# A change to a kernel

A Trainium2 kernel in raw Bass. Each change is traced through the code before it is run; then its result is given, and at the end why.

## The inputs

From the reference program:

~~~python
kernel_name = 'mk_flamingo_gated_d1_seqx_r8_3b777a'
~~~

The reference program's inputs, by name, type and shape:

~~~text
x: float32 [4, 256, 128]
ctx_2048: float32 [4, 256, 256]
mask_BxS2_fk1: float32 [4, 256]
g_xattn: float32 [1]
g_ffn: float32 [1]
L0_xattn_W_src: float32 [256, 256]
L0_xattn_b_src: float32 [256]
L0_xattn_W_tgt: float32 [128, 128]
L0_xattn_b_tgt: float32 [128]
L0_xattn_W_out: float32 [128, 256]
L0_xattn_b_out: float32 [128]
L0_ffn_router_w: float32 [128, 8]
L0_ffn_router_b: float32 [8]
L0_ffn_w1: float32 [8, 128, 1024]
L0_ffn_b1: float32 [8, 1024]
L0_ffn_w2: float32 [8, 512, 128]
L0_ffn_b2: float32 [8, 128]
~~~

## The kernel

This version passes the check below.

~~~python
import concourse.bass as bass
from concourse import mybir
from contextlib import ExitStack
B, S, D, F = 4, 256, 128, 256
H, HD = 8, 16
HP = 32
G, HG = 2, 4
P = 128
N = B * S
NT = N // P
E, HID = 8, 512
ROUTED = NT + E - 1
HC = HID // P
PAY = D + 1
EPS = 1e-5
MASKED = -2.0 ** 100
NOWHERE = 4 * N
A_ID, A_WK, A_BQK, A_MASK, A_GATES, A_END = 0, 128, 640, 644, 652, 654
B_WQ, B_RW, B_RB, B_TRI, B_THR, B_PRI, B_ROW, B_TILE, B_TROW = 0, 256, 264, 272, 400, 464, 472, 488, 608
B_END = 623
WARM_UP = 58
VPAD_SET, QBD_SET, FILL_SET = 5, 6, 8
C_WV, C_WOX, C_WOA, C_BV, C_BO, C_END = 0, 256, 384, 512, 640, 768
assert B_TROW + ROUTED == B_END
def build(nc, x, ctxT, mask_row, key_mask, query_mask, pack_a, pack_b, pack_c, w1, b1, w2, b2, out):
    f32, f32r, bf16, i32 = mybir.dt.float32, mybir.dt.float32r, mybir.dt.bfloat16, mybir.dt.int32
    ALU, ACT, AX = mybir.AluOpType, mybir.ActivationFunctionType, mybir.AxisListType
    ds = bass.ds
    slots = nc.dram_tensor("slots", (E * N + P, PAY), f32).ap()
    x1_dram = nc.dram_tensor("x1_dram", (N, D), f32).ap()
    with ExitStack() as ctx:
        def sb(name, shape, dt=f32):
            return ctx.enter_context(nc.sbuf_tensor(name, shape, dt))
        def sem(name):
            return ctx.enter_context(nc.semaphore(name))
        a_sb = sb("a_sb", [P, A_END])
        ident = a_sb[:, A_ID:A_ID + P]
        b_sb = sb("b_sb", [P, B_END])
        wq_sb = b_sb[:, B_WQ:B_WQ + G * P]
        rw_sb, rb_sb = b_sb[:, B_RW:B_RW + E], b_sb[:, B_RB:B_RB + E]
        c_sb = sb("c_sb", [P, C_END])
        wv_sb = c_sb[:, C_WV:C_WV + 2 * D].rearrange("p (f d) -> p f d", f=2)
        wox_sb, woa_sb = c_sb[:, C_WOX:C_WOX + D], c_sb[:, C_WOA:C_WOA + D]
        bv_sb, bo_sb = c_sb[:, C_BV:C_BV + D], c_sb[:, C_BO:C_BO + D]
        maskcol_sb = sb("maskcol_sb", [P, NT])
        tg = sb("tg", [P, 2])
        warm = sb("warm", [1, 2])
        w1_sb = sb("w1_sb", [P, E * 2 * HID])
        w2_sb = sb("w2_sb", [P, E * HC * D])
        b2_sb = sb("b2_sb", [P, E * D])
        tri_bf = sb("tri_bf", [P, P], bf16)
        ones_bf = sb("ones_bf", [P, P], bf16)
        ones_f = sb("ones_f", [P, E])
        stats = sb("stats", [P, NT, 6])
        mv = sb("mv", [P, NT, 2])
        veps = sb("veps", [P, NT])
        rstd = sb("rstd", [P, NT])
        stats2 = sb("stats2", [P, NT, 6])
        mv2 = sb("mv2", [P, NT, 2])
        veps2 = sb("veps2", [P, NT])
        rstd2 = sb("rstd2", [P, NT])
        half_neg = sb("half_neg", [P, NT])
        xnT = sb("xnT", [P, N])
        k1 = sb("k1", [P, G, N])
        q1 = sb("q1", [P, G, N])
        k1r = sb("k1r", [P, G, N], f32r)
        q1r = sb("q1r", [P, G, N], f32r)
        vpad = sb("vpad", [P, NT, H, HP])
        negmax = sb("negmax", [P, 2, G, 2, P])
        q2 = sb("q2", [P, 2, G, S])
        x1 = sb("x1", [P, NT, D])
        qbd = sb("qbd", [P, 2, G, HG, S])
        probs = sb("probs", [P, G, 2, HG, S])
        o_sb = sb("o_sb", [P, G * S])
        rec = sb("rec", [P, 4, HG])
        attn = sb("attn", [P, 2, G, HG * HD])
        attnT = sb("attnT", [P, S])
        bot = sb("bot", [P, D])
        pay = sb("pay", [P, NT, PAY])
        xn2T = sb("xn2T", [P, S])
        xb = sb("xb", [P, NT, D])
        early = sb("early", [P, E * 2 * HID])
        b1_sb = early
        taken = [0]
        def carve(*shape):
            n = 1
            for d in shape:
                n *= d
            v = early[:, taken[0]:taken[0] + n]
            taken[0] += n
            return v.rearrange("p (a b) -> p a b", a=shape[0]) if len(shape) == 2 else v
        ctx_sb, maskkq, xn, x_sb = carve(2, N), carve(2, N), carve(NT, D), carve(NT, D)
        bmv = carve(NT, D)
        wk_sb = a_sb[:, A_WK:A_WK + 2 * G * P].rearrange("p (f o) -> p f o", f=2)
        bqk_sb = a_sb[:, A_BQK:A_BQK + 2 * G].rearrange("p (s g) -> p s g", s=2)
        assert taken[0] <= E * 2 * HID
        mask4, masked4 = [probs[0:HG, g, 0, :, :].rearrange("p j t -> p (j t)") for g in range(2)]
        gsb, asb = k1[:, 0, :].rearrange("p (a b) -> p a b", a=2), k1[:, 1, :].rearrange("p (a b) -> p a b", a=2)
        sg, u = q1[:, 0, :].rearrange("p (a b) -> p a b", a=2), q1[:, 1, :].rearrange("p (a b) -> p a b", a=2)
        gT = xb[:, :, :].rearrange("p t d -> p (t d)").rearrange("p (a b) -> p a b", a=2)
        lg = sb("lg", [P, 2, E])
        lmax = sb("lmax", [P, 2])
        hit = sb("hit", [P, 2, E])
        key = sb("key", [P, 2, E])
        kmax = sb("kmax", [P, 2])
        onehot = sb("onehot", [P, NT, E], bf16)
        before = sb("before", [P, NT + 1, E], bf16)
        over = sb("over", [P, E, E])
        ntile = sb("ntile", [P, E])
        ends = sb("ends", [P, E])
        place = sb("place", [P, 2, E])
        placed = sb("placed", [P, 2, E])
        posf = sb("posf", [P, 2])
        pos = sb("pos", [P, NT], i32)
        past = sb("past", [P, ROUTED, E])
        npast = sb("npast", [P, ROUTED])
        expert = sb("expert", [P, ROUTED], i32)
        skip = sb("skip", [P, E])
        skipped = sb("skipped", [P, ROUTED, E])
        rowsum = sb("rowsum", [P, ROUTED])
        rowplus = sb("rowplus", [P, ROUTED])
        first_row = sb("first_row", [P, ROUTED], i32)
        fill = sb("fill", [P, PAY])
        xs = sb("xs", [P, 2, PAY])
        ids = sb("ids", [P, ROUTED], i32)
        x1g = sb("x1g", [P, 2, D])
        xT = sb("xT", [P, 2, P])
        yb = sb("yb", [P, 2, D])
        res = sb("res", [P, 2, D])
        bank = [ctx.enter_context(nc.psum_tensor(f"bank{i}", [P, 512], f32)) for i in range(8)]
        x_in, mask_in, a_in, b_in, c_in = map(sem, "x_in mask_in a_in b_in c_in".split())
        w1_in, w2_in, b1_in = map(sem, "w1_in w2_in b1_in".split())
        pool_set, chain, bot_rdy, achain = map(sem, "pool_set dve_step bot_rdy act_step".split())
        masked_rdy, var_rdy, rstd_rdy, xn_rdy = map(sem, "masked_rdy var_rdy rstd_rdy xn_rdy".split())
        ctx_in, kmask_in, qmask_in, masked_in = [[sem(f"{name}{half}") for half in range(2)] for name in
                                                 "ctx_in kmask_in qmask_in masked_in".split()]
        xnT_ps, xnT_rdy, kq_ps, kq_rdy, kqr_rdy, v_ps, v_rdy, bmv_rdy, tg_rdy, xb_rdy = map(
            sem, "xnT_ps xnT_rdy kq_ps kq_rdy kqr_rdy v_ps v_rdy bmv_rdy tg_rdy xb_rdy".split())
        s1_ps, max_rdy, mt_ps, q2_rdy, qbd_rdy, s2_ps, exp_rdy, av_ps, o_rdy = map(
            sem, "s1_ps max_rdy mt_ps q2_rdy qbd_rdy s2_ps exp_rdy av_ps o_rdy".split())
        sum_ps, attn_rdy, proj_ps, var2_rdy, rstd2_rdy, xn2_rdy, xn2T_ps, xn2T_rdy, lg_ps, lg_rdy, hot_rdy = map(
            sem, "sum_ps attn_rdy proj_ps var2_rdy rstd2_rdy xn2_rdy xn2T_ps xn2T_rdy lg_ps lg_rdy hot_rdy".split())
        rank_ps, pos_rdy, expert_rdy, row_rdy, filled, id_rdy, sent, b2t_rdy, x1_rdy, x1_out, maskcol_rdy, col_rdy = map(
            sem, "rank_ps pos_rdy expert_rdy row_rdy filled id_rdy sent b2t_rdy x1_rdy x1_out maskcol_rdy col_rdy".split())
        oT_ps, norm_rdy, aT_ps = map(sem, "oT_ps norm_rdy aT_ps".split())
        ids_rdy, yb_rdy, x1g_clear = map(sem, "ids_rdy yb_rdy x1g_clear".split())
        x1g_in = [sem("x1g_in0"), sem("x1g_in1")]
        xs_in = [sem("xs_in0"), sem("xs_in1")]
        out_done = [sem("out_done0"), sem("out_done1")]
        xT_ps, xT_rdy, hg_ps, ha_ps, g_rdy, a_rdy, sg_rdy, u_rdy, gT_ps, gT_rdy, y_ps, fin_rdy = map(
            sem, "xT_ps xT_rdy hg_ps ha_ps g_rdy a_rdy sg_rdy u_rdy gT_ps gT_rdy y_ps fin_rdy".split())
        block = ctx.enter_context(nc.Block())
        STEPS = range(-2, ROUTED + 1)
        def is_tile(i):
            return 0 <= i < ROUTED
        def columns(half):
            return slice(half * 512, half * 512 + 512)
        @block.sync
        def _(sp):
            def load_context(half):
                sp.dma_start(ctx_sb[:, :, columns(half)],
                             ctxT.rearrange("(f p) t -> p f t", p=P)[:, :, columns(half)]).then_inc(ctx_in[half], 16)
            sp.dma_start(x_sb, x.rearrange("(t p) d -> p t d", p=P)).then_inc(x_in, 16)
            load_context(0)
            sp.wait_ge(kmask_in[0], 16)
            sp.dma_start(b_sb[:, :], pack_b).then_inc(b_in, 16)
            sp.dma_start(maskkq[:, 1, columns(0)], query_mask[:, columns(0)]).then_inc(qmask_in[0], 16)
            sp.dma_start(c_sb[:, :], pack_c).then_inc(c_in, 16)
            load_context(1)
            sp.dma_start(maskkq[:, 1, columns(1)], query_mask[:, columns(1)]).then_inc(qmask_in[1], 16)
            sp.wait_ge(masked_in[1], 16)
            sp.dma_start(w1_sb[:, :].rearrange("p (e f) -> p e f", e=E), w1.rearrange("e p f -> p e f")).then_inc(w1_in, 16)
            sp.dma_start(w2_sb[:, :].rearrange("p (e c d) -> p e c d", e=E, c=HC),
                         w2.rearrange("e (c p) d -> p e c d", p=P)).then_inc(w2_in, 16)
            sp.wait_ge(v_rdy, NT)
            sp.wait_ge(kq_rdy, 8)
            sp.wait_ge(xb_rdy, 1)
            sp.dma_start(b1_sb[:, :], b1.rearrange("e f -> (e f)").partition_broadcast(P)).then_inc(b1_in, 16)
            sp.dma_start(b2_sb[:, :], b2.rearrange("e f -> (e f)").partition_broadcast(P)).then_inc(b1_in, 16)
            for b in range(B):
                sp.wait_ge(x1_rdy, b + 1)
                sp.dma_start(x1_dram[b * S:(b + 1) * S, :].rearrange("(t p) d -> p t d", p=P),
                             x1[:, 2 * b:2 * b + 2, :]).then_inc(x1_out, 16)
            sp.wait_ge(row_rdy, 1)
            sp.wait_ge(sent, 16 * NT)
            def load(i):
                r = sp.value_load(first_row[0:1, ds(i, 1)], min_val=0, max_val=E * N)
                if i >= 2:
                    sp.wait_ge(xT_ps, i - 1)
                    sp.wait_ge(ids_rdy, i - 1)
                sp.dma_start(xs[:, i % 2, :], slots[ds(r, P), :]).then_inc(xs_in[i % 2], 16)
            for i in range(ROUTED):
                load(i)
            for par in range(2):
                sp.wait_ge(out_done[par], 16 * ((ROUTED + 1 - par) // 2))
        @block.gpsimd
        def _(pool):
            nc.gpsimd.memset(ones_bf[:, :], 1.0).then_inc(pool_set, 1)
            nc.gpsimd.memset(half_neg[:, :], -0.5).then_inc(pool_set, 1)
            nc.gpsimd.memset(negmax[:, :, :, :, :], 0.0).then_inc(pool_set, 1)
            nc.gpsimd.memset(vpad[:, :, :, HD:HD + 1], 1.0).then_inc(pool_set, 1)
            nc.gpsimd.memset(vpad[:, :, :, HD + 1:HP], 0.0).then_inc(pool_set, 1)
            pool.wait_ge(pool_set, 2)
            pool.wait_ge(var_rdy, 1)
            for t in (0, 4):
                nc.gpsimd.tensor_tensor(rstd[:, t:t + 4], veps[:, t:t + 4], half_neg[:, t:t + 4], ALU.pow).then_inc(rstd_rdy, 1)
            nc.gpsimd.memset(qbd[:, :, :, :, :], 0.0).then_inc(pool_set, 1)
            nc.gpsimd.memset(fill[:, 0:D], 0.0).then_inc(pool_set, 1)
            nc.gpsimd.iota(fill[:, D:PAY].bitcast(i32), pattern=[[0, 1]], base=NOWHERE,
                           channel_multiplier=0).then_inc(pool_set, 1)
            nc.gpsimd.iota(pay[:, :, D:PAY].bitcast(i32), pattern=[[P, NT], [0, 1]], base=0,
                           channel_multiplier=1).then_inc(id_rdy, 1)
            nc.gpsimd.memset(x1g[:, :, :], 0.0).then_inc(x1g_clear, 1)
            nc.gpsimd.memset(before[:, 0, :], 0.0).then_inc(pool_set, 1)
            nc.gpsimd.memset(ones_f[:, :], 1.0).then_inc(pool_set, 1)
            pool.wait_ge(a_in, 16)
            nc.gpsimd.tensor_copy(maskcol_sb[:, :], a_sb[:, A_MASK:A_MASK + NT]).then_inc(maskcol_rdy, 1)
            pool.wait_ge(c_in, 16)
            pool.wait_ge(maskcol_rdy, 1)
            nc.gpsimd.tensor_tensor(bmv, bv_sb.unsqueeze(1).broadcast_to([P, NT, D]),
                                    maskcol_sb[:, :].unsqueeze(2).broadcast_to([P, NT, D]), ALU.mult).then_inc(bmv_rdy, 1)
            pool.wait_ge(tg_rdy, 1)
            nc.gpsimd.tensor_scalar(bot[:, :], bo_sb, tg[:, 0:1], None, ALU.mult).then_inc(bot_rdy, 1)
            pool.wait_ge(bot_rdy, 1)
            pool.wait_ge(x_in, 16)
            nc.gpsimd.tensor_tensor(xb[:, :, :], x_sb, bot[:, :].unsqueeze(1).broadcast_to([P, NT, D]), ALU.add).then_inc(xb_rdy, 1)
            pool.wait_ge(pool_set, FILL_SET)
            pool.dma_start(slots.rearrange("(i p) d -> p i d", p=P),
                           fill[:, :].unsqueeze(1).broadcast_to([P, E * N // P + 1, PAY])).then_inc(filled, 16)
            pool.wait_ge(b_in, 16)
            nc.gpsimd.tensor_copy(tri_bf[:, :], b_sb[:, B_TRI:B_TRI + P]).then_inc(pool_set, 1)
            def scatter_rows(b):
                pool.wait_ge(pos_rdy, b + 1)
                for t in range(2 * b, 2 * b + 2):
                    pool.indirect_dma_start(out=slots, out_offset=bass.IndirectOffsetOnAxis(ap=pos[:, t:t + 1], axis=0),
                                            in_=pay[:, t, :], in_offset=None).then_inc(sent, 16)
            for b in range(B):
                if b >= 2:
                    scatter_rows(b - 2)
                pool.wait_ge(var2_rdy, b + 1)
                nc.gpsimd.tensor_tensor(rstd2[:, 2 * b:2 * b + 2], veps2[:, 2 * b:2 * b + 2], half_neg[:, 0:2],
                                        ALU.pow).then_inc(rstd2_rdy, 1)
                if b == 0:
                    pool.wait_ge(b1_in, 32)
                    nc.gpsimd.tensor_scalar(b2_sb[:, :], b2_sb[:, :], tg[:, 1:2], None, ALU.mult).then_inc(b2t_rdy, 1)
                    pool.wait_ge(filled, 16)
                    pool.wait_ge(id_rdy, 1)
            for b in range(B - 2, B):
                scatter_rows(b)
            pool.wait_ge(x1_out, 16 * B)
            pool.wait_ge(x1g_clear, 1)
            for s in STEPS:
                i = s - 1
                if is_tile(i):
                    pool.wait_ge(fin_rdy, i + 1)
                    pool.indirect_dma_start(out=out, out_offset=bass.IndirectOffsetOnAxis(ap=ids[:, i:i + 1], axis=0),
                                            in_=res[:, i % 2, :], in_offset=None, bounds_check=N - 1,
                                            oob_is_err=False).then_inc(out_done[i % 2], 16)
                i = s + 1
                if is_tile(i):
                    pool.wait_ge(ids_rdy, i + 1)
                    pool.indirect_dma_start(out=x1g[:, i % 2, :], out_offset=None, in_=x1_dram,
                                            in_offset=bass.IndirectOffsetOnAxis(ap=ids[:, i:i + 1], axis=0),
                                            bounds_check=N - 1, oob_is_err=False).then_inc(x1g_in[i % 2], 16)
        @block.scalar
        def _(act):
            act.dma_start(mask4[:, :], mask_row.partition_broadcast(HG)).then_inc(mask_in, 16)
            for half in range(2):
                act.dma_start(maskkq[:, 0, columns(half)], key_mask[:, columns(half)]).then_inc(kmask_in[half], 16)
                if half == 0:
                    act.dma_start(a_sb[:, :], pack_a).then_inc(a_in, 16)
                    act.wait_ge(masked_rdy, 1)
                act.wait_ge(kmask_in[half], 16)
                act.dma_start(maskkq[HD + 1::HP, 0, columns(half)], masked4[:, columns(half)]).then_inc(masked_in[half], 16)
            act.wait_ge(pool_set, 1)
            nc.scalar.activation(warm[:, 0:1], ones_bf[0:1, 0:1], ACT.Exp).then_inc(achain, 1)
            def copy_xnT(half):
                act.wait_ge(xnT_ps, half + 1)
                nc.scalar.activation(xnT[:, columns(half)], bank[XNT_BANK[half]][:, :], ACT.Copy).then_inc(xnT_rdy, 1)
            def round_blocks(first, last):
                for n in range(first, last):
                    side, g, half = BLOCKS[n]
                    src, dst = ((k1, k1r), (q1, q1r))[side]
                    act.wait_ge(kq_rdy, n + 1)
                    nc.scalar.activation(dst[:, g, columns(half)], src[:, g, columns(half)], ACT.Copy).then_inc(kqr_rdy, 1)
            copy_xnT(0)
            round_blocks(0, 4)
            copy_xnT(1)
            act.wait_ge(a_in, 16)
            nc.scalar.activation(tg[:, :], a_sb[:, A_GATES:A_GATES + 2], ACT.Tanh).then_inc(tg_rdy, 1)
            act.wait_ge(pool_set, QBD_SET)
            def spread_queries(b, heads):
                act.wait_ge(q2_rdy, b + 1)
                if b >= 2:
                    act.wait_ge(s2_ps, 8 * (b - 1))
                for j in heads:
                    nc.scalar.activation(qbd[HP * j:HP * (j + 1), b % 2, :, j, :], q2[HP * j:HP * (j + 1), b % 2, :, :],
                                         ACT.Copy).then_inc(qbd_rdy, 1)
            def exponentials(b, g, ns):
                if b >= 1:
                    act.wait_ge(av_ps, 2 * (b - 1) + g + 1)
                for n in ns:
                    st, hf = n // 2, n % 2
                    m = 8 * b + 4 * g + n
                    act.wait_ge(s2_ps, m + 1)
                    nc.scalar.activation(probs[:, g, st, 2 * hf:2 * hf + 2, :].rearrange("p j t -> p (j t)"),
                                         bank[4 + m % 2][:, :], ACT.Exp, scale=HD ** -0.5).then_inc(exp_rdy, 1)
            spread_queries(0, range(HG))
            round_blocks(4, 7)
            for b in range(B + 2):
                if b < B:
                    exponentials(b, 0, [0, 1])
                if b >= 2:
                    act.wait_ge(xn2T_ps, b - 1)
                    nc.scalar.activation(xn2T[:, :], bank[1][:, 0:S], ACT.Copy).then_inc(xn2T_rdy, 1)
                if b < B:
                    exponentials(b, 0, [2, 3])
                if b == 0:
                    round_blocks(7, 8)
                elif b + 1 < B:
                    spread_queries(b + 1, [0, 1])
                if b < B:
                    exponentials(b, 1, [0, 1])
                if b == 0:
                    spread_queries(1, [0, 1])
                if 1 <= b <= B:
                    act.wait_ge(aT_ps, b)
                    if b >= 2:
                        act.wait_ge(proj_ps, b - 1)
                    nc.scalar.activation(attnT[:, :], bank[7][:, 0:S], ACT.Copy).then_inc(attn_rdy, 1)
                if b < B:
                    exponentials(b, 1, [2, 3])
                if b + 1 < B:
                    spread_queries(b + 1, [2, 3])
                if b < B:
                    act.wait_ge(av_ps, 2 * b + 2)
                    if b >= 1:
                        act.wait_ge(oT_ps, b)
                    nc.scalar.activation(o_sb[:, :], bank[6][:, :], ACT.Copy).then_inc(o_rdy, 1)
                if b == B - 1:
                    nc.scalar.activation(warm[:, 1:2], ones_bf[0:1, 0:1], ACT.Sigmoid).then_inc(achain, 1)
            for s in STEPS:
                i = s + 2
                if is_tile(i):
                    act.wait_ge(xT_ps, i + 1)
                    if i >= 2:
                        act.wait_ge(ha_ps, i - 1)
                    nc.scalar.activation(xT[:, i % 2, :], bank[4][:, 0:P], ACT.Copy).then_inc(xT_rdy, 1)
                i = s + 1
                if is_tile(i):
                    act.wait_ge(g_rdy, i + 1)
                    if i >= 2:
                        act.wait_ge(u_rdy, i - 1)
                    nc.scalar.activation(sg[:, i % 2, :], gsb[:, i % 2, :], ACT.Sigmoid).then_inc(sg_rdy, 1)
                i = s
                if is_tile(i):
                    act.wait_ge(gT_ps, i + 1)
                    if i >= 2:
                        act.wait_ge(y_ps, i - 1)
                    nc.scalar.activation(gT[:, i % 2, :], bank[5][:, :], ACT.Copy).then_inc(gT_rdy, 1)
        @block.vector
        def _(dve):
            linked = [0]
            def link(ins):
                ins.then_inc(chain, 1)
                linked[0] += 1
                dve.wait_ge(chain, linked[0])
            dve.wait_ge(mask_in, 16)
            nc.vector.tensor_scalar(masked4[:, :], mask4[:, :], 0.0, MASKED, ALU.is_equal, ALU.mult).then_inc(masked_rdy, 1)
            dve.wait_ge(x_in, 16)
            for t in range(NT):
                last = nc.vector.bn_stats(stats[:, t, :], x_sb[:, t, :])
                if t < NT - 1:
                    last.then_inc(chain, 1)
                    linked[0] += 1
            link(last)
            for t in range(NT):
                last = nc.vector.bn_aggr(mv[:, t, :], stats[:, t, :])
            link(last)
            nc.vector.tensor_scalar(veps[:, :], mv[:, :, 1], EPS, None, ALU.add).then_inc(var_rdy, 1)
            def keys_queries(n):
                side, g, half = BLOCKS[n]
                cols = slice(half * 512, half * 512 + 512)
                dve.wait_ge(kq_ps, n + 1)
                dve.wait_ge((masked_in, qmask_in)[side][half], 16)
                nc.vector.scalar_tensor_tensor((k1, q1)[side][:, g, cols], bank[KQ_BANK[n]][:, :],
                                               bqk_sb[:, 1 - side, g:g + 1], maskkq[:, side, cols],
                                               ALU.add, ALU.mult).then_inc(kq_rdy, 1)
            def masked_values(half):
                dve.wait_ge(bmv_rdy, 1)
                dve.wait_ge(v_ps, half + 1)
                for t in range(4 * half, 4 * half + 4):
                    nc.vector.scalar_tensor_tensor(vpad[:, t, :, 0:HD],
                                                   bank[V_BANK[t // 4]][:, t % 4 * D:t % 4 * D + D].rearrange("p (h d) -> p h d", h=H),
                                                   maskcol_sb[:, t:t + 1], bmv[:, t, :].rearrange("p (h d) -> p h d", h=H),
                                                   ALU.mult, ALU.add).then_inc(v_rdy, 1)
            def maxima(b, g, heads=range(HG)):
                if b >= 2 and g == 0:
                    dve.wait_ge(mt_ps, b - 1)
                for j in heads:
                    dve.wait_ge(s1_ps, (2 * b + g) * HG + j + 1)
                    nc.vector.tensor_reduce(negmax[:, b % 2, g, :, HP * j + HD], bank[j][:, :].rearrange("p (t s) -> p t s", t=2),
                                            AX.X, ALU.max, negate=True).then_inc(max_rdy, 1)
            def shift_queries(b):
                dve.wait_ge(mt_ps, b + 1)
                if b >= 2:
                    dve.wait_ge(qbd_rdy, HG * (b - 1))
                nc.vector.tensor_tensor(q2[:, b % 2, :, :], q1[:, :, b * S:(b + 1) * S],
                                        bank[3][:, :].rearrange("p (g t) -> p g t", g=G), ALU.add).then_inc(q2_rdy, 1)
            def normalise(b):
                dve.wait_ge(oT_ps, b + 1)
                o = bank[7][:, :].rearrange("p (n j c) -> p n j c", n=4, j=HG)
                link(nc.vector.reciprocal(rec[:, :, :], o[:, :, :, HD]))
                if b >= 1:
                    dve.wait_ge(aT_ps, b)
                for g in range(G):
                    nc.vector.tensor_tensor(attn[:, :, g, :].rearrange("p t (j d) -> p t j d", j=HG),
                                            o[:, 2 * g:2 * g + 2, :, 0:HD],
                                            rec[:, 2 * g:2 * g + 2, :].unsqueeze(3).broadcast_to([P, 2, HG, HD]),
                                            ALU.mult).then_inc(norm_rdy, 1)
            def residual(b):
                dve.wait_ge(proj_ps, b + 1)
                dve.wait_ge(xb_rdy, 1)
                nc.vector.scalar_tensor_tensor(x1[:, 2 * b:2 * b + 2, :],
                                               bank[7][:, 0:2 * D].rearrange("p (t d) -> p t d", t=2), tg[:, 0:1],
                                               xb[:, 2 * b:2 * b + 2, :], ALU.mult, ALU.add).then_inc(x1_rdy, 1)
                dve.wait_ge(x1_rdy, b + 1)
                nc.vector.bn_stats(stats2[:, 2 * b, :], x1[:, 2 * b, :]).then_inc(chain, 1)
                linked[0] += 1
                link(nc.vector.bn_stats(stats2[:, 2 * b + 1, :], x1[:, 2 * b + 1, :]))
                nc.vector.bn_aggr(mv2[:, 2 * b, :], stats2[:, 2 * b, :])
                link(nc.vector.bn_aggr(mv2[:, 2 * b + 1, :], stats2[:, 2 * b + 1, :]))
                nc.vector.tensor_scalar(veps2[:, 2 * b:2 * b + 2], mv2[:, 2 * b:2 * b + 2, 1], EPS, None,
                                        ALU.add).then_inc(var2_rdy, 1)
            def second_norm(b):
                dve.wait_ge(rstd2_rdy, b + 1)
                for t in range(2 * b, 2 * b + 2):
                    nc.vector.tensor_scalar(pay[:, t, 0:D], x1[:, t, :], mv2[:, t, 0:1], rstd2[:, t:t + 1],
                                            ALU.subtract, ALU.mult).then_inc(xn2_rdy, 1)
            def route(b):
                dve.wait_ge(lg_ps, b + 1)
                nc.vector.tensor_tensor(lg[:, :, :], bank[2][:, 0:2 * E].rearrange("p (t e) -> p t e", t=2),
                                        rb_sb[:, :].unsqueeze(1).broadcast_to([P, 2, E]), ALU.add).then_inc(lg_rdy, 1)
                dve.wait_ge(lg_rdy, b + 1)
                link(nc.vector.tensor_reduce(lmax[:, :], lg[:, :, :], AX.X, ALU.max))
                link(nc.vector.tensor_tensor(hit[:, :, :], lg[:, :, :], lmax[:, :].unsqueeze(2).broadcast_to([P, 2, E]), ALU.is_equal))
                link(nc.vector.tensor_tensor(key[:, :, :], hit[:, :, :],
                                             b_sb[:, B_PRI:B_PRI + E].unsqueeze(1).broadcast_to([P, 2, E]), ALU.mult))
                link(nc.vector.tensor_reduce(kmax[:, :], key[:, :, :], AX.X, ALU.max))
                nc.vector.tensor_tensor(onehot[:, 2 * b:2 * b + 2, :], key[:, :, :],
                                        kmax[:, :].unsqueeze(2).broadcast_to([P, 2, E]), ALU.is_equal).then_inc(hot_rdy, 1)
            def places(b):
                dve.wait_ge(hot_rdy, b + 1)
                for t in range(2 * b, 2 * b + 2):
                    nc.vector.tensor_tensor(before[:, t + 1, :], before[:, t, :], onehot[:, t, :], ALU.add).then_inc(col_rdy, 1)
                    dve.wait_ge(col_rdy, t + 1)
                dve.wait_ge(rank_ps, b + 1)
                link(nc.vector.tensor_tensor(place[:, :, :], bank[2][:, 32:32 + 2 * E].rearrange("p (t e) -> p t e", t=2),
                                             b_sb[:, B_ROW:B_ROW + 2 * E].rearrange("p (t e) -> p t e", t=2), ALU.add))
                link(nc.vector.tensor_tensor(placed[:, :, :], place[:, :, :], onehot[:, 2 * b:2 * b + 2, :], ALU.mult))
                link(nc.vector.tensor_reduce(posf[:, :], placed[:, :, :], AX.X, ALU.add))
                nc.vector.tensor_copy(pos[:, 2 * b:2 * b + 2], posf[:, :]).then_inc(pos_rdy, 1)
            dve.wait_ge(a_in, 16)
            keys_queries(0)
            keys_queries(1)
            for t in range(NT):
                dve.wait_ge(rstd_rdy, t // 4 + 1)
                nc.vector.tensor_scalar(xn[:, t, :], x_sb[:, t, :], mv[:, t, 0:1], rstd[:, t:t + 1],
                                        ALU.subtract, ALU.mult).then_inc(xn_rdy, 1)
            keys_queries(2)
            keys_queries(3)
            dve.wait_ge(pool_set, VPAD_SET)
            maxima(0, 0)
            maxima(0, 1)
            shift_queries(0)
            for n in range(4, 7):
                keys_queries(n)
            masked_values(0)
            maxima(1, 0)
            keys_queries(7)
            maxima(1, 1)
            dve.wait_ge(b_in, 16)
            for b in range(B + 2):
                if b >= 2:
                    route(b - 2)
                if b + 1 < B:
                    shift_queries(b + 1)
                if 1 <= b <= B:
                    normalise(b - 1)
                if b >= 2:
                    places(b - 2)
                if b + 2 < B:
                    maxima(b + 2, 0)
                if b == 0:
                    masked_values(1)
                if 1 <= b <= B:
                    residual(b - 1)
                if b + 2 < B:
                    maxima(b + 2, 1, [0, 1])
                if 1 <= b <= B:
                    second_norm(b - 1)
                if b + 2 < B:
                    maxima(b + 2, 1, [2, 3])
            total = bank[0][:, 0:E]
            link(nc.vector.tensor_tensor(over[:, :, :], total.unsqueeze(2).broadcast_to([P, E, E]),
                                         b_sb[:, B_THR:B_THR + E * E].rearrange("p (e k) -> p e k", e=E), ALU.is_gt))
            link(nc.vector.tensor_reduce(ntile[:, :], over[:, :, :], AX.X, ALU.add))
            nc.vector.tensor_scalar(skip[:, :], ntile[:, :], -float(P), float(N), ALU.mult, ALU.add).then_inc(chain, 1)
            linked[0] += 1
            link(nc.vector.tensor_tensor_scan(ends[:, :], ones_f[:, :], ntile[:, :], 0.0, ALU.mult, ALU.add))
            link(nc.vector.tensor_tensor(past[:, :, :], ends[:, :].unsqueeze(1).broadcast_to([P, ROUTED, E]),
                                         b_sb[:, B_TILE:B_TROW].rearrange("p (i e) -> p i e", i=ROUTED), ALU.is_le))
            link(nc.vector.tensor_tensor(skipped[:, :, :], past[:, :, :], skip[:, :].unsqueeze(1).broadcast_to([P, ROUTED, E]),
                                         ALU.mult))
            link(nc.vector.tensor_reduce(rowsum[:, :], skipped[:, :, :], AX.X, ALU.add))
            link(nc.vector.tensor_tensor(rowplus[:, :], rowsum[:, :], b_sb[:, B_TROW:B_END], ALU.add))
            nc.vector.tensor_scalar(first_row[:, :], rowplus[:, :], float(E * N), None, ALU.min).then_inc(row_rdy, 1)
            link(nc.vector.tensor_reduce(npast[:, :], past[:, :, :], AX.X, ALU.add))
            nc.vector.tensor_scalar(expert[:, :], npast[:, :], float(E - 1), None, ALU.min).then_inc(expert_rdy, 1)
            dve.wait_ge(expert_rdy, 1)
            dve.wait_ge(b2t_rdy, 1)
            def dve_expert(i):
                return dve.value_load(expert[0:1, i:i + 1], min_val=0, max_val=E - 1)
            e = []
            for s in STEPS:
                i = s + 2
                if is_tile(i):
                    dve.wait_ge(xs_in[i % 2], 16 * (i // 2 + 1))
                    nc.vector.tensor_copy(ids[:, ds(i, 1)], xs[:, i % 2, D:PAY].bitcast(i32)).then_inc(ids_rdy, 1)
                i = s + 1
                if is_tile(i):
                    if i == 0:
                        dve.wait_ge(b1_in, 32)
                    if i == 0:
                        e.append(dve_expert(0))
                    dve.wait_ge(hg_ps, i + 1)
                    nc.vector.tensor_tensor(gsb[:, i % 2, :], bank[2 * (i % 2)][:, :],
                                            b1_sb[:, ds(e[i] * (2 * HID) + HID, HID)], ALU.add).then_inc(g_rdy, 1)
                    dve.wait_ge(ha_ps, i + 1)
                    nc.vector.tensor_tensor(asb[:, i % 2, :], bank[2 * (i % 2) + 1][:, :],
                                            b1_sb[:, ds(e[i] * (2 * HID), HID)], ALU.add).then_inc(a_rdy, 1)
                    if i + 1 < ROUTED:
                        e.append(dve_expert(i + 1))
                    dve.wait_ge(a_rdy, i + 1)
                    dve.wait_ge(sg_rdy, i + 1)
                    if i >= 2:
                        dve.wait_ge(gT_ps, i - 1)
                    nc.vector.tensor_tensor(u[:, i % 2, :], asb[:, i % 2, :], sg[:, i % 2, :], ALU.mult).then_inc(u_rdy, 1)
                i = s - 1
                if is_tile(i):
                    dve.wait_ge(y_ps, i + 1)
                    nc.vector.scalar_tensor_tensor(yb[:, i % 2, :], bank[6 + i % 2][:, 0:D], tg[:, 1:2],
                                                   b2_sb[:, ds(e[i] * D, D)], ALU.mult, ALU.add).then_inc(yb_rdy, 1)
                    dve.wait_ge(x1g_in[i % 2], 16 * (i // 2 + 1))
                    if i >= 2:
                        dve.wait_ge(out_done[i % 2], 16 * (i // 2))
                    dve.wait_ge(yb_rdy, i + 1)
                    nc.vector.tensor_tensor(res[:, i % 2, :], yb[:, i % 2, :], x1g[:, i % 2, :],
                                            ALU.add).then_inc(fin_rdy, 1)
        @block.tensor
        def _(pe):
            pe.wait_ge(pool_set, 1)
            for n in range(WARM_UP):
                nc.tensor.matmul(bank[0][:, 0:P], ones_bf[:, :], ones_bf[:, :], start=True, stop=True)
            def project(n):
                side, g, half = BLOCKS[n]
                cols = slice(half * 512, half * 512 + 512)
                if side == 0:
                    for f in range(2):
                        mm = nc.tensor.matmul(bank[KQ_BANK[n]][:, :], wk_sb[:, f, g * P:(g + 1) * P], ctx_sb[:, f, cols],
                                              start=f == 0, stop=f == 1)
                else:
                    mm = nc.tensor.matmul(bank[KQ_BANK[n]][:, :], wq_sb[:, g * P:(g + 1) * P], xnT[:, cols], start=True, stop=True)
                mm.then_inc(kq_ps, 1)
            def transpose_xn(half):
                for t in range(4 * half, 4 * half + 4):
                    pe.wait_ge(xn_rdy, t + 1)
                    mm = nc.tensor.transpose(bank[XNT_BANK[half]][:, t % 4 * P:t % 4 * P + P], xn[:, t, :], ident)
                mm.then_inc(xnT_ps, 1)
            def project_values(half):
                pe.wait_ge(kq_rdy, (3, 8)[half])
                for t in range(4 * half, 4 * half + 4):
                    for f in range(2):
                        mm = nc.tensor.matmul(bank[V_BANK[half]][:, t % 4 * D:t % 4 * D + D], ctx_sb[:, f, t * P:(t + 1) * P],
                                              wv_sb[:, f, :], start=f == 0, stop=f == 1)
                mm.then_inc(v_ps, 1)
            pe.wait_ge(a_in, 16)
            pe.wait_ge(ctx_in[0], 16)
            project(0)
            project(1)
            transpose_xn(0)
            pe.wait_ge(b_in, 16)
            pe.wait_ge(xnT_rdy, 1)
            project(2)
            project(3)
            pe.wait_ge(kq_rdy, 1)
            transpose_xn(1)
            def scores_for_max(b, groups=range(G)):
                for g in groups:
                    n = 2 * b + g
                    for tt in range(2):
                        for j in range(HG):
                            if tt == 0 and n >= 1:
                                pe.wait_ge(max_rdy, (n - 1) * HG + j + 1)
                            if tt == 0 and g == 0 and j == 2 and b >= 4:
                                pe.wait_ge(pos_rdy, b - 3)
                            if tt == 0 and g == 0 and j == 3 and b >= 1:
                                pe.wait_ge(q2_rdy, b)
                            q0 = b * S + tt * P
                            mm = nc.tensor.matmul(bank[j][:, tt * S:(tt + 1) * S], q1r[HP * j:HP * (j + 1), g, q0:q0 + P],
                                                  k1r[HP * j:HP * (j + 1), g, b * S:(b + 1) * S], start=True, stop=True)
                            if tt == 1:
                                mm.then_inc(s1_ps, 1)
            def transpose_max(b):
                pe.wait_ge(max_rdy, 2 * HG * (b + 1))
                for g in range(G):
                    for tt in range(2):
                        c = (2 * g + tt) * P
                        mm = nc.tensor.transpose(bank[3][:, c:c + P], negmax[:, b % 2, g, tt, :], ident)
                mm.then_inc(mt_ps, 1)
            def scores(b, g, ns):
                pe.wait_ge(qbd_rdy, HG * (b + 1))
                for n in ns:
                    st, hf = n // 2, n % 2
                    m = 8 * b + 4 * g + n
                    if m >= 2:
                        pe.wait_ge(exp_rdy, m - 1)
                    k0 = b * S + st * P
                    nc.tensor.matmul(bank[4 + m % 2][:, :], k1[:, g, k0:k0 + P],
                                     qbd[:, b % 2, g, 2 * hf:2 * hf + 2, :].rearrange("p j t -> p (j t)"),
                                     start=True, stop=True).then_inc(s2_ps, 1)
            def values(b, g):
                if g == 0 and b >= 1:
                    pe.wait_ge(o_rdy, b)
                for st in range(2):
                    pe.wait_ge(exp_rdy, 8 * b + 4 * g + 2 * st + 2)
                    for j in range(HG):
                        mm = nc.tensor.matmul(bank[6][HP * j:HP * (j + 1), g * S:(g + 1) * S], vpad[:, 2 * b + st, HG * g + j, :],
                                              probs[:, g, st, j, :], start=st == 0, stop=st == 1)
                mm.then_inc(av_ps, 1)
            def transpose_output(b):
                pe.wait_ge(o_rdy, b + 1)
                if b >= 1:
                    pe.wait_ge(x1_rdy, b)
                else:
                    pe.wait_ge(v_rdy, NT)
                for n in range(4):
                    mm = nc.tensor.transpose(bank[7][:, n * P:(n + 1) * P], o_sb[:, n * P:(n + 1) * P], ident)
                mm.then_inc(oT_ps, 1)
            def transpose_attention(b):
                pe.wait_ge(norm_rdy, 2 * (b + 1))
                for tt in range(2):
                    mm = nc.tensor.transpose(bank[7][:, tt * P:(tt + 1) * P], attn[:, tt, :, :].rearrange("p g c -> p (g c)"), ident)
                mm.then_inc(aT_ps, 1)
            def output_projection(b):
                pe.wait_ge(attn_rdy, b + 1)
                for tt in range(2):
                    t0 = b * S + tt * P
                    o = bank[7][:, tt * D:(tt + 1) * D]
                    nc.tensor.matmul(o, xnT[:, t0:t0 + P], wox_sb, start=True, stop=False)
                    mm = nc.tensor.matmul(o, attnT[:, tt * P:(tt + 1) * P], woa_sb, start=False, stop=True)
                mm.then_inc(proj_ps, 1)
            def transpose_norm(b):
                pe.wait_ge(xn2_rdy, 2 * (b + 1))
                pe.wait_ge(max_rdy, 2 * HG * min(b + 4, B))
                for tt in range(2):
                    mm = nc.tensor.transpose(bank[1][:, tt * P:tt * P + P], pay[:, 2 * b + tt, 0:D], ident)
                mm.then_inc(xn2T_ps, 1)
            def router(b):
                pe.wait_ge(xn2T_rdy, b + 1)
                for tt in range(2):
                    mm = nc.tensor.matmul(bank[2][:, tt * E:(tt + 1) * E], xn2T[:, tt * P:(tt + 1) * P], rw_sb,
                                          start=True, stop=True)
                mm.then_inc(lg_ps, 1)
            def ranks(b):
                pe.wait_ge(hot_rdy, b + 1)
                pe.wait_ge(pool_set, 11)
                r = bank[2][:, 32:32 + 2 * E].rearrange("p (t e) -> p t e", t=2)
                nc.tensor.matmul(r, tri_bf[:, :], onehot[:, 2 * b:2 * b + 2, :], start=True, stop=False)
                pe.wait_ge(col_rdy, 2 * b + 1)
                mm = nc.tensor.matmul(r, ones_bf[:, :], before[:, 2 * b:2 * b + 2, :], start=False, stop=True)
                if b == B - 1:
                    pe.wait_ge(col_rdy, NT)
                    mm = nc.tensor.matmul(bank[0][:, 0:E], ones_bf[:, :], before[:, NT, :], start=True, stop=True)
                mm.then_inc(rank_ps, 1)
            pe.wait_ge(kqr_rdy, 4)
            scores_for_max(0, [0])
            pe.wait_ge(ctx_in[1], 16)
            pe.wait_ge(kq_rdy, 2)
            project(4)
            scores_for_max(0, [1])
            pe.wait_ge(xnT_rdy, 2)
            project(5)
            pe.wait_ge(kq_rdy, 4)
            project(6)
            transpose_max(0)
            scores_for_max(1, [0])
            pe.wait_ge(c_in, 16)
            project_values(0)
            pe.wait_ge(kq_rdy, 6)
            for b in range(B + 2):
                if b < B:
                    scores(b, 0, [0, 1])
                if b >= 2:
                    transpose_norm(b - 2)
                if b < B:
                    scores(b, 0, [2])
                if b >= 2:
                    router(b - 2)
                if b < B:
                    scores(b, 0, [3])
                if b == 0:
                    pe.wait_ge(kq_rdy, 7)
                    project(7)
                    scores_for_max(1, [1])
                elif b + 1 < B:
                    transpose_max(b + 1)
                if 1 <= b <= B:
                    transpose_output(b - 1)
                if b < B:
                    pe.wait_ge(v_rdy, NT if b >= 2 else NT // 2)
                    values(b, 0)
                if b >= 2:
                    ranks(b - 2)
                if b < B:
                    scores(b, 1, [0, 1])
                if b == 0:
                    transpose_max(1)
                if 1 <= b <= B:
                    transpose_attention(b - 1)
                if b == 0:
                    pe.wait_ge(kqr_rdy, 8)
                if b + 2 < B:
                    scores_for_max(b + 2, [0])
                if b < B:
                    scores(b, 1, [2, 3])
                if b == 0:
                    project_values(1)
                if 1 <= b <= B:
                    output_projection(b - 1)
                if b < B:
                    values(b, 1)
                if b + 2 < B:
                    scores_for_max(b + 2, [1])
            def pe_expert(i):
                return pe.value_load(expert[0:1, i:i + 1], min_val=0, max_val=E - 1)
            e = []
            for s in STEPS:
                i = s + 2
                if is_tile(i):
                    pe.wait_ge(xs_in[i % 2], 16 * (i // 2 + 1))
                    if i >= 1:
                        pe.wait_ge(xT_rdy, i)
                    nc.tensor.transpose(bank[4][:, 0:P], xs[:, i % 2, 0:D], ident).then_inc(xT_ps, 1)
                i = s + 1
                if is_tile(i):
                    if i == 0:
                        pe.wait_ge(w1_in, 16)
                        pe.wait_ge(expert_rdy, 1)
                        e.append(pe_expert(0))
                    pe.wait_ge(xT_rdy, i + 1)
                    if i >= 2:
                        pe.wait_ge(a_rdy, i - 1)
                    nc.tensor.matmul(bank[2 * (i % 2)][:, :], xT[:, i % 2, :], w1_sb[:, ds(e[i] * (2 * HID) + HID, HID)],
                                     start=True, stop=True).then_inc(hg_ps, 1)
                    nc.tensor.matmul(bank[2 * (i % 2) + 1][:, :], xT[:, i % 2, :], w1_sb[:, ds(e[i] * (2 * HID), HID)],
                                     start=True, stop=True).then_inc(ha_ps, 1)
                    if i + 1 < ROUTED:
                        e.append(pe_expert(i + 1))
                i = s
                if is_tile(i):
                    pe.wait_ge(u_rdy, i + 1)
                    if i >= 1:
                        pe.wait_ge(gT_rdy, i)
                    for c in range(HC):
                        mm = nc.tensor.transpose(bank[5][:, c * P:(c + 1) * P], u[:, i % 2, c * P:(c + 1) * P], ident)
                    mm.then_inc(gT_ps, 1)
                i = s - 1
                if is_tile(i):
                    if i == 0:
                        pe.wait_ge(w2_in, 16)
                    pe.wait_ge(gT_rdy, i + 1)
                    if i >= 2:
                        pe.wait_ge(fin_rdy, i - 1)
                    for c in range(HC):
                        mm = nc.tensor.matmul(bank[6 + i % 2][:, 0:D], gT[:, i % 2, c * P:(c + 1) * P],
                                              w2_sb[:, ds(e[i] * (HC * D) + c * D, D)], start=c == 0, stop=c == HC - 1)
                    mm.then_inc(y_ps, 1)
BLOCKS = [(0, 0, 0), (0, 1, 0), (1, 0, 0), (1, 1, 0), (0, 0, 1), (0, 1, 1), (1, 0, 1), (1, 1, 1)]
KQ_BANK = [4, 5, 6, 7, 5, 4, 7, 7]
XNT_BANK = [0, 4]
V_BANK = [6, 7]
def pad_heads(a):
    import numpy as np
    a = a.reshape(a.shape[:-1] + (H, HD))
    return np.concatenate([a, np.zeros(a.shape[:-1] + (HP - HD,), a.dtype)], -1).reshape(a.shape[:-2] + (H * HP,))
def shape_constants():
    import numpy as np
    f = np.float32
    c = np.zeros((P, B_END - B_TRI), f)
    o = -B_TRI
    c[:, o + B_TRI:o + B_TRI + P] = np.triu(np.ones((P, P), f), 1)
    c[:, o + B_THR:o + B_THR + E * E] = np.tile(np.arange(E) * P, E)
    c[:, o + B_PRI:o + B_PRI + E] = E - np.arange(E)
    c[:, o + B_ROW:o + B_ROW + 2 * E] = np.tile(np.arange(E) * N, 2)
    c[:, o + B_TILE:o + B_TROW] = np.repeat(np.arange(ROUTED), E)
    c[:, o + B_TROW:o + B_END] = np.arange(ROUTED) * P
    return c
def kernel(x, ctx_2048, mask_BxS2_fk1, g_xattn, g_ffn, L0_xattn_W_src, L0_xattn_b_src, L0_xattn_W_tgt, L0_xattn_b_tgt,
           L0_xattn_W_out, L0_xattn_b_out, L0_ffn_router_w, L0_ffn_router_b, L0_ffn_w1, L0_ffn_b1, L0_ffn_w2, L0_ffn_b2):
    import numpy as np
    import concourse.bacc as bacc
    from concourse.bass_utils import run_bass_kernel_spmd as run
    a = np.asarray
    consts = shape_constants()
    mask = a(mask_BxS2_fk1).reshape(1, N)
    w_src, b_src, w_out = a(L0_xattn_W_src), a(L0_xattn_b_src), a(L0_xattn_W_out)
    row = np.arange(P) % HP
    key_mask, query_mask = np.zeros((P, N), np.float32), np.zeros((P, N), np.float32)
    key_mask[row < HD], key_mask[row == HD] = mask, 1
    query_mask[row < HD], query_mask[row == HD + 1] = mask, 1
    bq = pad_heads(a(L0_xattn_b_tgt)).reshape(G, P).T.copy()
    bk = pad_heads(b_src[:D]).reshape(G, P).T.copy()
    bq[row == HD + 1] = 1
    bk[(row == HD) | (row == HD + 1)] = 1
    def by_rows(m):
        return m.reshape(-1, P, m.shape[1]).transpose(1, 0, 2).reshape(P, -1)
    def on_all(v):
        return np.broadcast_to(v, (P, v.size))
    arrays = {
        "x": a(x).reshape(N, D),
        "ctxT": a(ctx_2048).reshape(N, F).T,
        "mask_row": mask.reshape(N), "key_mask": key_mask, "query_mask": query_mask,
        "pack_a": np.concatenate([np.eye(P, dtype=np.float32), by_rows(pad_heads(w_src[:D].T)), bq, bk, mask.reshape(NT, P).T,
                                  on_all(a(g_xattn)), on_all(a(g_ffn))], 1),
        "pack_b": np.concatenate([pad_heads(a(L0_xattn_W_tgt).T), a(L0_ffn_router_w),
                                  on_all(a(L0_ffn_router_b)), consts], 1),
        "pack_c": np.concatenate([by_rows(w_src[D:].T), w_out[:, :D].T, w_out[:, D:].T, on_all(b_src[D:]),
                                  on_all(a(L0_xattn_b_out))], 1),
        "w1": a(L0_ffn_w1), "b1": a(L0_ffn_b1), "w2": a(L0_ffn_w2), "b2": a(L0_ffn_b2),
    }
    nc = bacc.Bacc("TRN2", target_bir_lowering=False, num_devices=1)
    arrays = {f"in_{k}": np.ascontiguousarray(v) for k, v in arrays.items()}
    args = [nc.dram_tensor(k, v.shape, mybir.dt.from_np(v.dtype), kind="ExternalInput").ap() for k, v in arrays.items()]
    out = nc.dram_tensor("out_0", (N, D), mybir.dt.float32, kind="ExternalOutput").ap()
    build(nc, *args, out)
    r = run(nc, [arrays], core_ids=[0])
    return np.asarray(r.results[0]["out_0"]).reshape(B, S, D)
~~~

## The check

Each version is built for the chip and then run in the instruction-level simulator with its race detector on. The run must end, and the outputs must be finite and agree with the reference within bounds. A version can fail by a data race, a semaphore race, a deadlock, NaN or inf, wrong values, a read of memory that it has not written, or a refusal by the build. The simulator fills memory that was never written with NaN and refuses most reads of bytes that still belong to an earlier tile.

## Change 1, to the kernel above

~~~diff
--- before.py
+++ after.py
@@ -161,14 +161,18 @@
                 sp.dma_start(ctx_sb[:, :, columns(half)],
                              ctxT.rearrange("(f p) t -> p f t", p=P)[:, :, columns(half)]).then_inc(ctx_in[half], 16)
             sp.dma_start(x_sb, x.rearrange("(t p) d -> p t d", p=P)).then_inc(x_in, 16)
+            sp.dma_start(maskkq[:, 0, columns(0)], key_mask[:, columns(0)]).then_inc(kmask_in[0], 16)
             load_context(0)
             sp.wait_ge(kmask_in[0], 16)
             sp.dma_start(b_sb[:, :], pack_b).then_inc(b_in, 16)
             sp.dma_start(maskkq[:, 1, columns(0)], query_mask[:, columns(0)]).then_inc(qmask_in[0], 16)
+            sp.dma_start(maskkq[:, 0, columns(1)], key_mask[:, columns(1)]).then_inc(kmask_in[1], 16)
             sp.dma_start(c_sb[:, :], pack_c).then_inc(c_in, 16)
             load_context(1)
             sp.dma_start(maskkq[:, 1, columns(1)], query_mask[:, columns(1)]).then_inc(qmask_in[1], 16)
-            sp.wait_ge(masked_in[1], 16)
+            sp.wait_ge(kmask_in[1], 16)
+            sp.wait_ge(masked_rdy, 1)
+            sp.dma_start(maskkq[HD + 1::HP, 0, columns(1)], masked4[:, columns(1)]).then_inc(masked_in[1], 16)
             sp.dma_start(w1_sb[:, :].rearrange("p (e f) -> p e f", e=E), w1.rearrange("e p f -> p e f")).then_inc(w1_in, 16)
             sp.dma_start(w2_sb[:, :].rearrange("p (e c d) -> p e c d", e=E, c=HC),
                          w2.rearrange("e (c p) d -> p e c d", p=P)).then_inc(w2_in, 16)
@@ -265,15 +269,12 @@
         @block.scalar
         def _(act):
             act.dma_start(mask4[:, :], mask_row.partition_broadcast(HG)).then_inc(mask_in, 16)
-            for half in range(2):
-                act.dma_start(maskkq[:, 0, columns(half)], key_mask[:, columns(half)]).then_inc(kmask_in[half], 16)
-                if half == 0:
-                    act.dma_start(a_sb[:, :], pack_a).then_inc(a_in, 16)
-                    act.wait_ge(masked_rdy, 1)
-                act.wait_ge(kmask_in[half], 16)
-                act.dma_start(maskkq[HD + 1::HP, 0, columns(half)], masked4[:, columns(half)]).then_inc(masked_in[half], 16)
             act.wait_ge(pool_set, 1)
             nc.scalar.activation(warm[:, 0:1], ones_bf[0:1, 0:1], ACT.Exp).then_inc(achain, 1)
+            act.dma_start(a_sb[:, :], pack_a).then_inc(a_in, 16)
+            act.wait_ge(masked_rdy, 1)
+            act.wait_ge(kmask_in[0], 16)
+            act.dma_start(maskkq[HD + 1::HP, 0, columns(0)], masked4[:, columns(0)]).then_inc(masked_in[0], 16)
             def copy_xnT(half):
                 act.wait_ge(xnT_ps, half + 1)
                 nc.scalar.activation(xnT[:, columns(half)], bank[XNT_BANK[half]][:, :], ACT.Copy).then_inc(xnT_rdy, 1)
@@ -461,12 +462,12 @@
                 link(nc.vector.tensor_reduce(posf[:, :], placed[:, :, :], AX.X, ALU.add))
                 nc.vector.tensor_copy(pos[:, 2 * b:2 * b + 2], posf[:, :]).then_inc(pos_rdy, 1)
             dve.wait_ge(a_in, 16)
-            keys_queries(0)
-            keys_queries(1)
-            for t in range(NT):
-                dve.wait_ge(rstd_rdy, t // 4 + 1)
-                nc.vector.tensor_scalar(xn[:, t, :], x_sb[:, t, :], mv[:, t, 0:1], rstd[:, t:t + 1],
-                                        ALU.subtract, ALU.mult).then_inc(xn_rdy, 1)
+            for half in range(2):
+                dve.wait_ge(rstd_rdy, half + 1)
+                for t in range(4 * half, 4 * half + 4):
+                    nc.vector.tensor_scalar(xn[:, t, :], x_sb[:, t, :], mv[:, t, 0:1], rstd[:, t:t + 1],
+                                            ALU.subtract, ALU.mult).then_inc(xn_rdy, 1)
+                keys_queries(half)
             keys_queries(2)
             keys_queries(3)
             dve.wait_ge(pool_set, VPAD_SET)
@@ -684,11 +685,10 @@
                     mm = nc.tensor.matmul(bank[0][:, 0:E], ones_bf[:, :], before[:, NT, :], start=True, stop=True)
                 mm.then_inc(rank_ps, 1)
             pe.wait_ge(kqr_rdy, 4)
-            scores_for_max(0, [0])
+            scores_for_max(0)
             pe.wait_ge(ctx_in[1], 16)
             pe.wait_ge(kq_rdy, 2)
             project(4)
-            scores_for_max(0, [1])
             pe.wait_ge(xnT_rdy, 2)
             project(5)
             pe.wait_ge(kq_rdy, 4)
~~~

### Trace

1. Hunks in order.
- Sync queue: gains both `key_mask` loads into `maskkq[:, 0, columns(h)]` (`kmask_in[0]`, `kmask_in[1]`). It loses `sp.wait_ge(masked_in[1], 16)` and gains waits on `kmask_in[1]` and `masked_rdy`, then the half-1 patch DMA from `masked4` (`masked_in[1]`).
- Scalar queue: loses the half loop. The `Exp` warm-up moves ahead of the `pack_a` load, and only the half-0 patch remains, behind `masked_rdy` and `kmask_in[0]`.
- Vector: xn tiles 0..3, block 0, xn tiles 4..7, block 1, instead of blocks 0 and 1 and then all eight tiles.
- Tensor: `scores_for_max(0)` runs both groups before `project(4)` (banks 0..3 against bank 5).

2. Sync start. Do the patch rows (partitions 17, 49, 81, 113 of `maskkq[:, 0, ...]`) still land after the full-column load? Half 0: sync issues the load, and scalar runs `act.wait_ge(kmask_in[0], 16)` before its patch. Half 1: both are on sync, with `sp.wait_ge(kmask_in[1], 16)` between them. The Trainium skill's DMA page says that one queue does not order two DMAs and that the full completion count does. Both pairs have that wait.

3. `masked4` source. Vector writes it with `masked_rdy` 1 once `mask_in` is 16. Scalar waits for `masked_rdy`, and sync now has its own `sp.wait_ge(masked_rdy, 1)`. Each reader holds the producer's semaphore. The patch operands are the same slices as before, `[4, 512]` on each side, with partitions in dim 0, so a different issuing queue brings no new shape.

4. Semaphore counts. Does any semaphore receive two DMAs? `kmask_in[0]`, `kmask_in[1]`, `masked_in[0]` and `masked_in[1]` get exactly one increment of 16 each. All their waits ask for 16, so no partial sum of two transfers can satisfy one. `kmask_in[0]` has two waiters, sync and scalar, and nothing clears it.

5. Startup cycle? Scalar: mask load, `pool_set` >= 1, warm-up, `pack_a`, `masked_rdy`, `kmask_in[0]`. Gpsimd's first memset needs nothing. Vector reaches `masked_rdy` after `mask_in` alone. Sync's `x_in` and `kmask_in[0]` loads precede any sync wait. Its later `masked_rdy` wait depends on no later sync DMA. Tensor's early `a_in` and `ctx_in[0]` waits are met by DMAs issued before any circular dependence. The start completes.

6. Warm-up before `pack_a`: `warm` and `ones_bf[0:1, 0:1]` are touched, the latter written by gpsimd's first memset. The wait `pool_set` 1 stands in front as before. `a_sb` readers (vector, tensor, gpsimd, the `Tanh`) all still wait for `a_in` 16.

7. Removed waits. Scalar loses its `kmask_in[1]` wait, and sync loses the `masked_in[1]` wait. Who used them? `masked4` is `probs[0:4, 1, 0]`, which scalar overwrites in `exponentials(0, 1, [0, 1])`. Could that happen while sync's patch DMA is still reading? Block 4 is side 0 half 1, so `keys_queries(4)` waits for `masked_in[1]` 16 before it raises `kq_rdy` to 5. Scalar's `round_blocks(4, 7)` waits for `kq_rdy` 5, 6 and 7 before any exponential. The DMA has completed by then. For half 0, `keys_queries(0)` waits for `masked_in[0]`, so `kq_rdy` 1 covers it.
`mask4` at `probs[0:4, 0, 0]` is read only by the vector op behind `masked_rdy`, and scalar waited for that.

8. `w1_sb` and `w2_sb` loads may now start while patch 1 is in flight. They are separate tensors with no earlier reader or writer. The `b1_sb` load reuses `early`, which holds `maskkq`, `xn`, `x_sb`, `ctx_sb` and `bmv`. It stays behind `v_rdy` 8, `kq_rdy` 8 and `xb_rdy` 1. `kq_rdy` 8 implies `masked_in[1]`, `qmask_in[1]`, all key loads and, by vector order, all xn tiles. Tensor's transposes of xn precede `project(7)`, so `kq_ps` 8 implies they finished.

9. Vector order by hand. half=0: `rstd_rdy` 1, xn 0..3, `xn_rdy` 4, then `keys_queries(0)` waits for `kq_ps` 1 and `masked_in[0]`, giving `kq_rdy` 1. half=1: `rstd_rdy` 2, xn 4..7, `xn_rdy` 8, then `keys_queries(1)`, giving `kq_rdy` 2. Previously `t // 4 + 1` gave 1 for tiles 0..3 and 2 for 4..7, so the thresholds are the same. `mv` was settled by the `link` after `bn_aggr`; `rstd` comes through `rstd_rdy`. `kq_rdy` still counts blocks in the order 0, 1, 2, 3, so tensor's numeric thresholds keep their meaning.

10. Does tensor meet it without a cycle? Tensor: `project(0)` and `project(1)` (banks 4, 5), then `transpose_xn(0)` into bank 0 needs `xn_rdy` 4, which vector gives before needing `kq_ps`. Scalar copies bank 0, giving `xnT_rdy` 1. `project(2)` and `project(3)` use banks 6 and 7. Then `kq_rdy` 1 guards bank 4, and tiles 4..7 are transposed there after `xn_rdy` 8. Vector needs only `kq_ps` 2 at block 1, already raised. No circular wait.

11. Group 1 scores moved up. Inputs: `k1r` and `q1r` group 1, columns 0..255, from blocks 1 and 3. `pe.wait_ge(kqr_rdy, 4)` covers blocks 0..3. The same wait implies scalar finished reading bank 0 in `copy_xnT(0)`. Group 0 (n=0) writes banks 0..3 with `s1_ps` 1..4. Group 1 (n=1) waits for `max_rdy` j+1 per bank before overwriting it.
Can vector supply those? It needs `kq_ps` 4, `VPAD_SET` 5 and `s1_ps` 1..4, none of which depends on `project(4)`. `maxima(0, 0)` raises `max_rdy` to 4, tensor raises `s1_ps` to 8, and `maxima(0, 1)` gives 8. Vector then waits for `mt_ps` 1.

12. Remaining tensor order: `ctx_in[1]` comes from sync behind `kmask_in[0]`, free of any tensor result. `project(4)` writes bank 5 after `kq_rdy` 2. `project(5)` writes bank 4 after `xnT_rdy` 2, which scalar gives once `xnT_ps` 2 is up. `project(6)` writes bank 7 after `kq_rdy` 4. `transpose_max(0)` needs `max_rdy` 8 and unlocks vector's `shift_queries(0)`, then `q2_rdy` 1 for the j=3 wait of batch 1. Vector then consumes blocks 4..6. The waits for `kq_rdy` 6, just before the main loop, and 7, in it, are met.

13. Middle and last trips: for b=2, `scores_for_max(2, [0])` has n=4 and waits for `max_rdy` 13..16. The loop is untouched, since `s1_ps` and `max_rdy` enter it with the old totals. Arithmetic and operands are unchanged everywhere, so values do not move.

14. Weighing: no fault appears. The riskiest new access is sync's patch DMA reading `masked4` with scalar's later exponentials overwriting it. `dve.wait_ge((masked_in, qmask_in)[side][half], 16)` in block 4, followed by scalar's `kq_rdy` 5 wait, closes it. The forecast is a pass.

Verdict before the run: it passes the check (chance of passing: 94 in 100).

### Result

The version passed the check.

## Why change 1 passed

A near version failed with a data race:

~~~text
RaceCondition: Single-core race (core 0)
READ(probs) without proper synchronization with prior op WRITE(probs) which is DVE instruction #1, but this READ is only synchronized with DVE instructions through #0. The current op is SDMA packets on HWDGE queue of SP (qSPDynamicHW) engines 0,1,2,3 (#9 on engine 0).
[cut]
~~~

From that version to this one:

~~~diff
--- before.py
+++ after.py
@@ -172,4 +172,5 @@
             sp.dma_start(maskkq[:, 1, columns(1)], query_mask[:, columns(1)]).then_inc(qmask_in[1], 16)
             sp.wait_ge(kmask_in[1], 16)
+            sp.wait_ge(masked_rdy, 1)
             sp.dma_start(maskkq[HD + 1::HP, 0, columns(1)], masked4[:, columns(1)]).then_inc(masked_in[1], 16)
             sp.dma_start(w1_sb[:, :].rearrange("p (e f) -> p e f", e=E), w1.rearrange("e p f -> p e f")).then_inc(w1_in, 16)
~~~

The likeliest break is the half-1 patch DMA, which moved from the scalar queue to sync. It reads `masked4`, a view of `probs` that vector writes with the `tensor_scalar` raising `masked_rdy`. In the kernel before, scalar issued both patches after `act.wait_ge(masked_rdy, 1)`. Sync never had that wait, so the move needs its own `sp.wait_ge(masked_rdy, 1)`, and the version has it.

The near version lacks only that line. Its remaining wait, `sp.wait_ge(kmask_in[1], 16)`, counts a DMA that sync itself issued, and says nothing about vector. The message fits: a READ of `probs` by the SP HWDGE queue against a WRITE by DVE instruction #1, with DVE known only through #0. The pair is likely the patch DMA and the `masked4` write: it is the only sync DMA that reads `probs`, and four engines match its four partitions. The rule comes from the message and the code: here each issuing queue needs a wait that follows the producer.

Overwriting is closed too: `keys_queries(4)` waits for `masked_in[1]` before `kq_rdy` 5, which scalar's `round_blocks(4, 7)` awaits ahead of any exponential.

On a chip. No chip run of this version is shown, and a pass in the simulator leaves that open.

The trace in hindsight. The forecast was right. Step 3 decided it: it gave sync "its own `sp.wait_ge(masked_rdy, 1)`", the line whose absence the near run reports as a race. Step 14 ranked the later overwrite of `masked4` as riskiest; the read before the write is what the near run exposed, and step 3 had already closed it. Recounted: `max_rdy` 13 to 16 for n=4, `kq_rdy` 5 to 7 in `round_blocks(4, 7)`, and `rstd_rdy` 1 and 2 for the two halves all hold. The pass settles for the simulator the doubts about the startup order, the vector reordering and both score groups ahead of `project(4)`; no step rested on left-out lines.

To carry over. When a DMA moves to another issuing queue, list every wait that stood before it on the old queue and check that the new queue waits on the producer of the DMA's source; a wait on the semaphore of a load that the new queue itself issued says nothing about a source that vector writes.
